# A change to a kernel

A Trainium2 kernel in raw Bass. Each change is traced through the code before it is run; then its result is given, and at the end why.

## The inputs

From the reference program:

~~~python
kernel_name = 'mk_dlrm_tower_d1_rec_r8_40e70d'
~~~

The reference program's inputs, by name, type and shape:

~~~text
r_bottom_output: float32 [512, 128]
ids: int32 [512, 26]
tbl_0: float32 [1000, 128]
tbl_1: float32 [125000, 128]
tbl_2: float32 [12500, 128]
tbl_3: float32 [1250, 128]
tbl_4: float32 [1000, 128]
tbl_5: float32 [1000, 128]
tbl_6: float32 [1250, 128]
tbl_7: float32 [1000, 128]
tbl_8: float32 [12500, 128]
tbl_9: float32 [1250, 128]
tbl_10: float32 [12500, 128]
tbl_11: float32 [12500, 128]
tbl_12: float32 [1250, 128]
tbl_13: float32 [1250, 128]
tbl_14: float32 [1250, 128]
tbl_15: float32 [1000, 128]
tbl_16: float32 [1000, 128]
tbl_17: float32 [1000, 128]
tbl_18: float32 [12500, 128]
tbl_19: float32 [12500, 128]
tbl_20: float32 [12500, 128]
tbl_21: float32 [1000, 128]
tbl_22: float32 [1000, 128]
tbl_23: float32 [1000, 128]
tbl_24: float32 [1000, 128]
tbl_25: float32 [1000, 128]
W_top1: float32 [479, 512]
b_top1: float32 [512]
W_top2: float32 [512, 256]
b_top2: float32 [256]
W_top3: float32 [256, 1]
~~~

## The kernel

This version passes the check below.

~~~python
from contextlib import ExitStack
import concourse.bass as bass
from concourse import mybir
F32 = mybir.dt.float32
F32R = mybir.dt.float32r
I32 = mybir.dt.int32
ALU = mybir.AluOpType
ACT = mybir.ActivationFunctionType
P = 128
BATCH = 512
TILES = BATCH // P
D = 128
TABLE_ROWS = [1000, 125000, 12500, 1250, 1000, 1000, 1250, 1000, 12500, 1250, 12500, 12500, 1250,
              1250, 1250, 1000, 1000, 1000, 12500, 12500, 12500, 1000, 1000, 1000, 1000, 1000]
TABLES = len(TABLE_ROWS)
FEATURES = TABLES + 1
HIDDEN1, HIDDEN2 = 512, 256
ROWS, CHUNKS = 1000, 8
SPREAD = ROWS // CHUNKS
ONE_HOT = [f for f in range(TABLES) if TABLE_ROWS[f] == ROWS][:8]
GATHERED = [f for f in range(TABLES) if f not in ONE_HOT]
POSITIONS = [0] + [f + 1 for f in ONE_HOT] + [f + 1 for f in GATHERED]
FIRST_GATHERED = 1 + len(ONE_HOT)
PER_FILL = 4
GROUPS = [range(i, min(i + PER_FILL, len(GATHERED))) for i in range(0, len(GATHERED), PER_FILL)]
CLASSES = 4
CLASS = P // CLASSES
Z_CHUNKS = -(-FEATURES // CLASSES)
FILL_BANKS = 3
W1_CHUNKS = Z_CHUNKS + 1
W1_PIECE = 2
W1_PIECES = W1_CHUNKS // W1_PIECE
BY_SCALAR = (CHUNKS - 1,)
HALF = P // 2
def order_of_work():
    g = [[("group", t, k) for k in range(len(GROUPS))] for t in range(TILES)]
    look_ups = [("one_hot", n) for n in range(len(ONE_HOT))]
    gram, layer1, turn, layer2, layer3 = ([(kind, t) for t in range(TILES)] for kind in STAGES)
    items = [("bottom",), look_ups[0]]
    early = g[0] + g[1][:-2]
    for n, look_up in enumerate(look_ups[1:]):
        items += [look_up] + early[n:n + 1]
    items += early[len(look_ups) - 1:]
    items += [gram[0]] + g[1][-2:] + [gram[1], layer1[0], g[2][0], turn[0], layer1[1], layer2[0], g[2][1], turn[1],
                                      layer3[0], g[2][2], layer2[1]] + g[2][3:]
    items += [gram[2], layer3[1]] + g[3][:-1] + [layer1[2], g[3][-1], gram[3], turn[2], layer2[2], layer3[2]]
    return items + [layer1[3], turn[3], layer2[3], layer3[3]]
STAGES = ("gram", "layer1", "turn", "layer2", "layer3")
WORK = order_of_work()
FILLS = [w for w in WORK if w[0] in ("bottom", "one_hot", "group", "turn")]
def emptied_by(n):
    return 1 if n < FILLS.index(("one_hot", len(ONE_HOT) - 1)) else n % 2
def fills_of(engine, before):
    return sum(emptied_by(n) == engine for n in range(before))
W1_AFTER = [FILLS.index(("one_hot", len(ONE_HOT) - 3)) + i for i in range(W1_PIECES)]
def looked_up(n):
    return FILLS.index(("one_hot", n)) + 1
def build(nc, bottom, ids, ids_by_table, tables, w1, w2, b2, w3, out):
    with ExitStack() as ctx:
        def sb(name, shape, dt=F32):
            return ctx.enter_context(nc.sbuf_tensor(name, shape, dt))
        def ps(name, shape):
            return ctx.enter_context(nc.psum_tensor(name, shape, F32))
        def sem(name):
            return ctx.enter_context(nc.semaphore(name))
        ids_sb = sb("ids_sb", [P, TILES, TABLES], I32)
        bottom_sb = sb("bottom_sb", [P, TILES, D])
        rows_sb = sb("rows_sb", [P, 2, len(GATHERED), D])
        feat = sb("feat", [P, BATCH, FEATURES])
        z = sb("z", [P, Z_CHUNKS, P])
        z_hi = sb("z_hi", [P, Z_CHUNKS, P], F32R)
        z_lo = sb("z_lo", [P, Z_CHUNKS, P], F32R)
        bottom_hi = sb("bottom_hi", [P, BATCH], F32R)
        bottom_lo = sb("bottom_lo", [P, BATCH], F32R)
        w1_sb = sb("w1_sb", [P, 2, W1_PIECE, HIDDEN1])
        w1_hi = sb("w1_hi", [P, W1_CHUNKS, HIDDEN1], F32R)
        w1_lo = sb("w1_lo", [P, W1_CHUNKS, HIDDEN1], F32R)
        w2_sb = sb("w2_sb", [P, HIDDEN1 // P, HIDDEN2])
        w3_sb = sb("w3_sb", [P, HIDDEN2 // P])
        b2_sb = sb("b2_sb", [P, HIDDEN2 // P])
        h1 = sb("h1", [P, HIDDEN1])
        h1_turned = sb("h1_turned", [P, HIDDEN1 // P, P])
        h2 = sb("h2", [P, HIDDEN2 // P, P])
        y_sb = sb("y_sb", [P, TILES])
        identity = sb("identity", [P, P])
        row_number_i = sb("row_number_i", [P, CHUNKS], I32)
        row_number = sb("row_number", [P, CHUNKS])
        minus_row = sb("minus_row", [P, CHUNKS])
        one = sb("one", [P, 1])
        distance = sb("distance", [P, BATCH])
        ids_bc = sb("ids_bc", [P, 2, BATCH], I32)
        table_sb = sb("table_sb", [P, 2, CHUNKS, D])
        table_hi = sb("table_hi", [P, 2, CHUNKS, D], F32R)
        table_lo = sb("table_lo", [P, 2, CHUNKS, D], F32R)
        one_hot = sb("one_hot", [P, 2, CHUNKS, BATCH], F32R)
        fill_ps = [ps(f"fill_ps{i}", [P, BATCH]) for i in range(FILL_BANKS)]
        gram_ps = ps("gram_ps", [P, CLASS, CLASS])
        h1_ps = [ps(f"h1_ps{i}", [P, HIDDEN1]) for i in range(2)]
        last_ps = ps("last_ps", [P, BATCH])
        h2_ps = [last_ps[:, mb * P:(mb + 1) * P] for mb in range(HIDDEN2 // P)]
        y_ps = last_ps[:, HIDDEN2:HIDDEN2 + TILES]
        ids_loaded = sem("ids_loaded")
        bottom_loaded = sem("bottom_loaded")
        table_loaded = [sem(f"table_loaded{i}") for i in range(2)]
        weights_loaded = sem("weights_loaded")
        w1_loaded = [sem(f"w1_loaded{i}") for i in range(2)]
        w1_hi_ready = sem("w1_hi_ready")
        w1_lo_ready = sem("w1_lo_ready")
        bottom_hi_ready = sem("bottom_hi_ready")
        bottom_lo_ready = sem("bottom_lo_ready")
        gathered = [[sem(f"gathered{t}_{k}") for k in range(len(GROUPS))] for t in range(TILES)]
        cleared = sem("cleared")
        identity_ready = sem("identity_ready")
        iota_ready = sem("iota_ready")
        one_ready = sem("one_ready")
        row_number_ready = sem("row_number_ready")
        minus_row_ready = sem("minus_row_ready")
        hi_ready = sem("hi_ready")
        lo_ready = sem("lo_ready")
        one_hot_ready = sem("one_hot_ready")
        one_hot_chunk_ready = sem("one_hot_chunk_ready")
        distance_ready = sem("distance_ready")
        z_preset = sem("z_preset")
        filled = sem("filled")
        emptied = [sem("emptied_by_vector"), sem("emptied_by_scalar")]
        gram_done = sem("gram_done")
        z_ready = [sem("z_ready_vector"), sem("z_ready_scalar")]
        z_hi_ready = sem("z_hi_ready")
        z_lo_ready = sem("z_lo_ready")
        layer1_done = sem("layer1_done")
        h1_ready = [sem("h1_ready_vector"), sem("h1_ready_scalar")]
        layer2_done = sem("layer2_done")
        h2_ready = [sem("h2_ready_vector"), sem("h2_ready_scalar")]
        layer3_done = sem("layer3_done")
        y_ready = sem("y_ready")
        stored = sem("stored")
        block = ctx.enter_context(nc.Block())
        @block.sync
        def _(sp):
            sp.dma_start(ids_sb[:], ids.rearrange("(p t) f -> p t f", t=TILES)).then_inc(ids_loaded, 16)
            def load_table(n):
                f = ONE_HOT[n]
                sp.dma_start(ids_bc[:, n % 2], ids_by_table[f:f + 1, :].to_broadcast([P, BATCH])).then_inc(table_loaded[n % 2], 16)
                src = tables[f].rearrange("(p c) d -> p c d", c=CHUNKS)
                most = SPREAD // 16 * 16
                sp.dma_start(table_sb[0:most, n % 2], src[0:most]).then_inc(table_loaded[n % 2], 16)
                sp.dma_start(table_sb[most:SPREAD, n % 2], src[most:SPREAD]).then_inc(table_loaded[n % 2], 16)
            def load_w1(i):
                sp.dma_start(w1_sb[:, i % 2], w1[:, i * W1_PIECE:(i + 1) * W1_PIECE]).then_inc(w1_loaded[i % 2], 16)
            load_table(0)
            sp.dma_start(bottom_sb[:], bottom.rearrange("(p t) d -> p t d", t=TILES)).then_inc(bottom_loaded, 16)
            load_table(1)
            load_w1(0)
            load_w1(1)
            for n in range(2, len(ONE_HOT)):
                sp.wait_ge(lo_ready, n - 1)
                sp.wait_ge(one_hot_chunk_ready, len(BY_SCALAR) * (n - 1))
                load_table(n)
            for i in range(2, W1_PIECES):
                sp.wait_ge(w1_lo_ready, i - 1)
                load_w1(i)
            sp.dma_start(w2_sb[:], w2.rearrange("(c p) m -> p c m", p=P)).then_inc(weights_loaded, 16)
            sp.dma_start(w3_sb[:], w3.rearrange("(p c) o -> p (c o)", p=P)).then_inc(weights_loaded, 16)
            sp.dma_start(b2_sb[:], b2.rearrange("(p c) -> p c", p=P)).then_inc(weights_loaded, 16)
            sp.wait_ge(y_ready, 1)
            sp.dma_start(out.rearrange("(p t) o -> p (t o)", t=TILES), y_sb[:]).then_inc(stored, 16)
            sp.wait_ge(stored, 16)
        @block.gpsimd
        def _(pool):
            pool.memset(identity[:], 0.0).then_inc(cleared, 1)
            pool.iota(row_number_i[:], pattern=[[1, CHUNKS]], base=0, channel_multiplier=CHUNKS).then_inc(iota_ready, 1)
            pool.wait_ge(cleared, 1)
            pool.affine_select(out=identity[:], in_=identity[:], compare_op=ALU.not_equal, fill=1.0, base=0,
                               pattern=[[-1, P]], channel_multiplier=1).then_inc(identity_ready, 1)
            pool.memset(one[:], 1.0).then_inc(one_ready, 1)
            pool.wait_ge(ids_loaded, 16)
            for t in range(TILES):
                for k, group in enumerate(GROUPS):
                    if t >= 2:
                        pool.wait_ge(filled, FILLS.index(("group", t - 2, k)) + 1)
                    for i in group:
                        f = GATHERED[i]
                        pool.indirect_dma_start(
                            rows_sb[:, t % 2, i, :], None, tables[f],
                            bass.IndirectOffsetOnAxis(ap=ids_sb[:, t, f:f + 1], axis=0),
                        ).then_inc(gathered[t][k], 16)
        def copy_on(engine):
            return nc.vector.tensor_copy if engine == 0 else nc.scalar.copy
        def empty_fill(eng, engine, n):
            bank = fill_ps[n % FILL_BANKS]
            eng.wait_ge(filled, n + 1)
            item = FILLS[n]
            if item[0] == "bottom":
                src = bank[:].rearrange("d (t p) -> d p t", t=TILES)
                dst = feat[:, :, 0].rearrange("d (p t) -> d p t", t=TILES)
                nc.scalar.copy(bottom_hi[:], bank[:]).then_inc(bottom_hi_ready, 1)
            elif item[0] == "one_hot":
                src, dst = bank[:], feat[:, :, 1 + item[1]]
            elif item[0] == "turn":
                src, dst = bank[:], h1_turned[:].rearrange("n b p -> n (b p)")
            else:
                _, t, k = item
                count, first = len(GROUPS[k]), FIRST_GATHERED + GROUPS[k][0]
                src = bank[:, 0:count * P].rearrange("d (i p) -> d p i", i=count)
                dst = feat[:, t::TILES, first:first + count]
            copy_on(engine)(dst, src).then_inc(emptied[engine], 1)
        def empty_gram(eng, engine, t):
            eng.wait_ge(gram_done, t + 1)
            if t >= 1:
                eng.wait_ge(z_hi_ready, t)
                eng.wait_ge(z_lo_ready, t)
            for j in range(CLASSES):
                if j // 2 != engine:
                    continue
                for c in range(CLASSES):
                    chunks = len(range(c, FEATURES, CLASSES))
                    src = gram_ps[CLASS * j:CLASS * j + FEATURES, :, c:FEATURES:CLASSES]
                    dst = z[CLASS * c:CLASS * c + FEATURES, 0:chunks, CLASS * j:CLASS * (j + 1)]
                    last = copy_on(engine)(dst, src.rearrange("f s g -> f g s"))
            last.then_inc(z_ready[engine], 1)
        @block.vector
        def _(dve):
            nc.vector.memset(z[:], 1.0).then_inc(z_preset, 1)
            dve.wait_ge(iota_ready, 1)
            nc.vector.tensor_copy(row_number[:], row_number_i[:]).then_inc(row_number_ready, 1)
            dve.wait_ge(row_number_ready, 1)
            def make_one_hot(n):
                dve.wait_ge(table_loaded[n % 2], 48 * (n // 2 + 1))
                if n >= 2:
                    dve.wait_ge(filled, looked_up(n - 2))
                for c in (c for c in range(CHUNKS) if c not in BY_SCALAR):
                    last = nc.vector.tensor_scalar(one_hot[0:SPREAD, n % 2, c], ids_bc[0:SPREAD, n % 2],
                                                   row_number[0:SPREAD, c:c + 1], None, ALU.is_equal)
                last.then_inc(one_hot_ready, 1)
                dve.wait_ge(hi_ready, n + 1)
                nc.vector.tensor_tensor(table_lo[0:SPREAD, n % 2], table_sb[0:SPREAD, n % 2],
                                        table_hi[0:SPREAD, n % 2].bitcast(F32), ALU.subtract).then_inc(lo_ready, 1)
            def split_w1(i):
                dve.wait_ge(w1_hi_ready, i + 1)
                nc.vector.tensor_tensor(w1_lo[:, i * W1_PIECE:(i + 1) * W1_PIECE], w1_sb[:, i % 2],
                                        w1_hi[:, i * W1_PIECE:(i + 1) * W1_PIECE].bitcast(F32),
                                        ALU.subtract).then_inc(w1_lo_ready, 1)
            make_one_hot(0)
            make_one_hot(1)
            for item in WORK:
                if item in FILLS:
                    n = FILLS.index(item)
                    if emptied_by(n) == 0:
                        empty_fill(dve, 0, n)
                    if item[0] == "bottom":
                        dve.wait_ge(emptied[1], 1)
                        nc.vector.tensor_tensor(bottom_lo[:].rearrange("d (t p) -> d t p", t=TILES),
                                                feat[:, :, 0].rearrange("d (p t) -> d t p", t=TILES),
                                                bottom_hi[:].bitcast(F32).rearrange("d (t p) -> d t p", t=TILES),
                                                ALU.subtract).then_inc(bottom_lo_ready, 1)
                    if item[0] == "one_hot" and item[1] + 2 < len(ONE_HOT):
                        make_one_hot(item[1] + 2)
                    if n in W1_AFTER:
                        split_w1(W1_AFTER.index(n))
                elif item[0] == "gram":
                    t = item[1]
                    if t == 0:
                        dve.wait_ge(z_preset, 1)
                    empty_gram(dve, 0, t)
                    dve.wait_ge(z_hi_ready, t + 1)
                    nc.vector.tensor_tensor(z_lo[:], z[:], z_hi[:].bitcast(F32), ALU.subtract).then_inc(z_lo_ready, 1)
                elif item[0] == "layer1":
                    t = item[1]
                    dve.wait_ge(layer1_done, t + 1)
                    nc.vector.tensor_scalar_max(h1[0:HALF], h1_ps[t % 2][0:HALF], 0.0).then_inc(h1_ready[0], 1)
                elif item[0] == "layer2":
                    dve.wait_ge(layer2_done, item[1] + 1)
                    for mb in range(HIDDEN2 // P):
                        last = nc.vector.tensor_scalar(h2[0:HALF, mb], h2_ps[mb][0:HALF], b2_sb[0:HALF, mb:mb + 1], 0.0,
                                                       ALU.add, ALU.max)
                    last.then_inc(h2_ready[0], 1)
            dve.wait_ge(layer3_done, 1)
            nc.vector.tensor_copy(y_sb[:], y_ps).then_inc(y_ready, 1)
        @block.scalar
        def _(act):
            def split_table(n):
                act.wait_ge(table_loaded[n % 2], 48 * (n // 2 + 1))
                if n >= 2:
                    act.wait_ge(filled, looked_up(n - 2))
                nc.scalar.copy(table_hi[0:SPREAD, n % 2], table_sb[0:SPREAD, n % 2]).then_inc(hi_ready, 1)
                for at, c in enumerate(BY_SCALAR):
                    done = n * len(BY_SCALAR) + at
                    if done:
                        act.wait_ge(one_hot_chunk_ready, done)
                    nc.scalar.activation(distance[0:SPREAD], ids_bc[0:SPREAD, n % 2], ACT.Abs,
                                         bias=minus_row[0:SPREAD, c:c + 1]).then_inc(distance_ready, 1)
                    act.wait_ge(distance_ready, done + 1)
                    nc.scalar.activation(one_hot[0:SPREAD, n % 2, c], distance[0:SPREAD], ACT.Relu,
                                         bias=one[0:SPREAD], scale=-1.0).then_inc(one_hot_chunk_ready, 1)
            def split_w1(i):
                act.wait_ge(w1_loaded[i % 2], 16 * (i // 2 + 1))
                nc.scalar.copy(w1_hi[:, i * W1_PIECE:(i + 1) * W1_PIECE], w1_sb[:, i % 2]).then_inc(w1_hi_ready, 1)
            act.wait_ge(row_number_ready, 1)
            nc.scalar.mul(minus_row[:], row_number[:], -1.0).then_inc(minus_row_ready, 1)
            act.wait_ge(minus_row_ready, 1)
            act.wait_ge(one_ready, 1)
            split_table(0)
            split_table(1)
            for item in WORK:
                if item in FILLS:
                    n = FILLS.index(item)
                    if emptied_by(n) == 1:
                        empty_fill(act, 1, n)
                    if item[0] == "one_hot" and item[1] + 2 < len(ONE_HOT):
                        split_table(item[1] + 2)
                    if n in W1_AFTER:
                        split_w1(W1_AFTER.index(n))
                elif item[0] == "gram":
                    t = item[1]
                    if t == 0:
                        act.wait_ge(z_preset, 1)
                    empty_gram(act, 1, t)
                    act.wait_ge(z_ready[0], t + 1)
                    act.wait_ge(z_ready[1], t + 1)
                    if t >= 1:
                        act.wait_ge(layer1_done, t)
                    nc.scalar.copy(z_hi[:], z[:]).then_inc(z_hi_ready, 1)
                elif item[0] == "layer1":
                    t = item[1]
                    act.wait_ge(layer1_done, t + 1)
                    nc.scalar.activation(h1[HALF:P], h1_ps[t % 2][HALF:P], ACT.Relu).then_inc(h1_ready[1], 1)
                elif item[0] == "layer2":
                    act.wait_ge(layer2_done, item[1] + 1)
                    for mb in range(HIDDEN2 // P):
                        last = nc.scalar.activation(h2[HALF:P, mb], h2_ps[mb][HALF:P], ACT.Relu, bias=b2_sb[HALF:P, mb:mb + 1])
                    last.then_inc(h2_ready[1], 1)
        @block.tensor
        def _(pe):
            def bank_free(n):
                m = n - FILL_BANKS
                if m >= 0:
                    pe.wait_ge(emptied[emptied_by(m)], fills_of(emptied_by(m), m + 1))
            def all_emptied(n):
                for engine in (0, 1):
                    pe.wait_ge(emptied[engine], fills_of(engine, n))
            def fill(n):
                item = FILLS[n]
                bank = fill_ps[n % FILL_BANKS]
                bank_free(n)
                if item[0] == "bottom":
                    pe.wait_ge(identity_ready, 1)
                    pe.wait_ge(bottom_loaded, 16)
                    for t in range(TILES):
                        last = nc.tensor.transpose(bank[:, t * P:(t + 1) * P], bottom_sb[:, t], identity[:])
                    last.then_inc(filled, 1)
                elif item[0] == "group":
                    _, t, k = item
                    pe.wait_ge(gathered[t][k], 16 * len(GROUPS[k]))
                    for at, i in enumerate(GROUPS[k]):
                        last = nc.tensor.transpose(bank[:, at * P:(at + 1) * P], rows_sb[:, t % 2, i], identity[:])
                    last.then_inc(filled, 1)
                elif item[0] == "turn":
                    for engine in (0, 1):
                        pe.wait_ge(h1_ready[engine], item[1] + 1)
                    for nb in range(HIDDEN1 // P):
                        last = nc.tensor.transpose(bank[:, nb * P:(nb + 1) * P], h1[:, nb * P:(nb + 1) * P], identity[:])
                    last.then_inc(filled, 1)
                else:
                    m = item[1]
                    pe.wait_ge(one_hot_ready, m + 1)
                    pe.wait_ge(one_hot_chunk_ready, len(BY_SCALAR) * (m + 1))
                    pe.wait_ge(lo_ready, m + 1)
                    for c in range(CHUNKS):
                        for part in (table_hi, table_lo):
                            last = nc.tensor.matmul(bank[:], part[0:SPREAD, m % 2, c], one_hot[0:SPREAD, m % 2, c],
                                                    start=(c == 0 and part is table_hi),
                                                    stop=(c == CHUNKS - 1 and part is table_lo))
                    last.then_inc(filled, 1)
            def gram(t, fills_before):
                all_emptied(fills_before)
                if t >= 1:
                    for engine in (0, 1):
                        pe.wait_ge(z_ready[engine], t)
                for s in range(CLASS):
                    for j in range(CLASSES):
                        e = feat[:, TILES * (CLASS * j + s) + t, :]
                        last = nc.tensor.matmul(gram_ps[CLASS * j:CLASS * j + FEATURES, s, 0:FEATURES], e, e,
                                                start=True, stop=True)
                last.then_inc(gram_done, 1)
            def layer1(t):
                into = h1_ps[t % 2]
                if t == 0:
                    pe.wait_ge(bottom_lo_ready, 1)
                    pe.wait_ge(w1_lo_ready, W1_PIECES)
                if t >= 2:
                    for engine in (0, 1):
                        pe.wait_ge(h1_ready[engine], t - 1)
                tile = slice(t * P, (t + 1) * P)
                for x, w in ((bottom_hi, w1_hi), (bottom_hi, w1_lo), (bottom_lo, w1_hi)):
                    nc.tensor.matmul(into[:], x[:, tile], w[:, Z_CHUNKS],
                                     start=(x is bottom_hi and w is w1_hi), stop=False)
                pe.wait_ge(z_hi_ready, t + 1)
                for g in range(Z_CHUNKS):
                    nc.tensor.matmul(into[:], z_hi[:, g], w1_hi[:, g], start=False, stop=False)
                    nc.tensor.matmul(into[:], z_hi[:, g], w1_lo[:, g], start=False, stop=False)
                pe.wait_ge(z_lo_ready, t + 1)
                for g in range(Z_CHUNKS):
                    last = nc.tensor.matmul(into[:], z_lo[:, g], w1_hi[:, g], start=False, stop=(g == Z_CHUNKS - 1))
                last.then_inc(layer1_done, 1)
            def layer2(t, fills_before):
                if t == 0:
                    pe.wait_ge(weights_loaded, 16 * 3)
                all_emptied(fills_before)
                for mb in range(HIDDEN2 // P):
                    for nb in range(HIDDEN1 // P):
                        last = nc.tensor.matmul(h2_ps[mb], w2_sb[:, nb, mb::HIDDEN2 // P], h1_turned[:, nb],
                                                start=(nb == 0), stop=(nb == HIDDEN1 // P - 1))
                last.then_inc(layer2_done, 1)
            def layer3(t):
                for engine in (0, 1):
                    pe.wait_ge(h2_ready[engine], t + 1)
                for mb in range(HIDDEN2 // P):
                    last = nc.tensor.matmul(y_ps[:, t:t + 1], h2[:, mb], w3_sb[:, mb:mb + 1],
                                            start=(mb == 0), stop=(mb == HIDDEN2 // P - 1))
                if t == TILES - 1:
                    last.then_inc(layer3_done, 1)
            fills = 0
            for item in WORK:
                if item in FILLS:
                    fill(fills)
                    fills += 1
                elif item[0] == "gram":
                    gram(item[1], fills)
                elif item[0] == "layer1":
                    layer1(item[1])
                elif item[0] == "layer2":
                    layer2(item[1], fills)
                else:
                    layer3(item[1])
def kernel(**inputs):
    import numpy as np
    import concourse.bacc as bacc
    from concourse.bass_utils import run_bass_kernel_spmd
    nc = bacc.Bacc("TRN2", target_bir_lowering=False, num_devices=1)
    arrays = {}
    def give(name, a):
        a = np.ascontiguousarray(a)
        arrays[name] = a
        return nc.dram_tensor(name, a.shape, mybir.dt.from_np(a.dtype), kind="ExternalInput").ap()
    w1 = np.asarray(inputs["W_top1"])
    pair = np.zeros((FEATURES, FEATURES), np.int64)
    pair[np.triu_indices(FEATURES, k=1)] = np.arange(FEATURES * (FEATURES - 1) // 2)
    pairs = np.zeros((P, W1_CHUNKS, HIDDEN1), w1.dtype)
    for j in range(FEATURES):
        for i in range(j):
            lo, hi = sorted((POSITIONS[i], POSITIONS[j]))
            pairs[CLASS * (j % CLASSES) + i, j // CLASSES] = w1[pair[lo, hi]]
    pairs[FEATURES, 0] = np.asarray(inputs["b_top1"])
    pairs[:, Z_CHUNKS] = w1[w1.shape[0] - D:]
    ids = np.asarray(inputs["ids"])
    out = nc.dram_tensor("y", (BATCH, 1), F32, kind="ExternalOutput").ap()
    build(nc, give("bottom", inputs["r_bottom_output"]), give("ids", ids), give("ids_by_table", ids.T),
          [give(f"tbl_{f}", inputs[f"tbl_{f}"]) for f in range(TABLES)], give("w1", pairs),
          give("w2", inputs["W_top2"]), give("b2", inputs["b_top2"]), give("w3", inputs["W_top3"]), out)
    return run_bass_kernel_spmd(nc, [arrays], core_ids=[0]).results[0]["y"]
~~~

## The check

Each version is built for the chip and then run in the instruction-level simulator with its race detector on. The run must end, and the outputs must be finite and agree with the reference within bounds. A version can fail by a data race, a semaphore race, a deadlock, NaN or inf, wrong values, a read of memory that it has not written, or a refusal by the build. The simulator fills memory that was never written with NaN and refuses most reads of bytes that still belong to an earlier tile. The race detector takes semaphore waits and drains, with what follows from them, as order. Queue order serves between TensorE's matmuls and transposes, except in the row-tile case below; on another engine it does not order a compute instruction's write after an earlier compute instruction's read, whatever the distance. It also counts as data races, when nothing orders them, two engines on one PSUM bank and 32-partition quadrant, reads included; two matmuls from different row tiles of one tiling mode into one bank and quadrant; and two Pool instructions in which different Q7 cores both read or both write the same 16 partitions, the cores being counted from each operand's start partition. A wait on an engine's compute instruction covers its earlier compute instructions. Most reads of SBUF or PSUM bytes last written under another tensor's name are refused, padding included.

## Change 1, to the kernel above

~~~diff
--- before.py
+++ after.py
@@ -24,6 +24,7 @@
 PER_FILL = 4
 GROUPS = [range(i, min(i + PER_FILL, len(GATHERED))) for i in range(0, len(GATHERED), PER_FILL)]
 CLASSES = 4
+ROUNDS = 2
 CLASS = P // CLASSES
 Z_CHUNKS = -(-FEATURES // CLASSES)
 FILL_BANKS = 3
@@ -41,9 +42,9 @@
     for n, look_up in enumerate(look_ups[1:]):
         items += [look_up] + early[n:n + 1]
     items += early[len(look_ups) - 1:]
-    items += [gram[0]] + g[1][-2:] + [gram[1], layer1[0], g[2][0], turn[0], layer1[1], layer2[0], g[2][1], turn[1],
-                                      layer3[0], g[2][2], layer2[1]] + g[2][3:]
-    items += [gram[2], layer3[1]] + g[3][:-1] + [layer1[2], g[3][-1], gram[3], turn[2], layer2[2], layer3[2]]
+    items += [gram[0]] + g[1][-2:] + [gram[1], g[2][0], layer1[0], g[2][1], g[2][2]] + g[2][3:] + [gram[2], layer1[1], turn[0], turn[1]]
+    items += [layer2[0], g[3][0], layer2[1], g[3][1], layer3[0], layer1[2], layer3[1]] + g[3][2:-1]
+    items += [turn[2], layer2[2], g[3][-1], gram[3], layer3[2]]
     return items + [layer1[3], turn[3], layer2[3], layer3[3]]
 STAGES = ("gram", "layer1", "turn", "layer2", "layer3")
 WORK = order_of_work()
@@ -52,7 +53,8 @@
     return 1 if n < FILLS.index(("one_hot", len(ONE_HOT) - 1)) else n % 2
 def fills_of(engine, before):
     return sum(emptied_by(n) == engine for n in range(before))
-W1_AFTER = [FILLS.index(("one_hot", len(ONE_HOT) - 3)) + i for i in range(W1_PIECES)]
+BEFORE_GRAM = sum(w in FILLS for w in WORK[:WORK.index(("gram", 0))])
+W1_AFTER = [FILLS.index(("one_hot", len(ONE_HOT) - 2)), FILLS.index(("one_hot", len(ONE_HOT) - 1)), BEFORE_GRAM - 2, BEFORE_GRAM - 1]
 def looked_up(n):
     return FILLS.index(("one_hot", n)) + 1
 def build(nc, bottom, ids, ids_by_table, tables, w1, w2, b2, w3, out):
@@ -67,20 +69,19 @@
         bottom_sb = sb("bottom_sb", [P, TILES, D])
         rows_sb = sb("rows_sb", [P, 2, len(GATHERED), D])
         feat = sb("feat", [P, BATCH, FEATURES])
-        z = sb("z", [P, Z_CHUNKS, P])
-        z_hi = sb("z_hi", [P, Z_CHUNKS, P], F32R)
-        z_lo = sb("z_lo", [P, Z_CHUNKS, P], F32R)
+        z = sb("z", [P, Z_CHUNKS, CLASSES, ROUNDS, CLASS // ROUNDS])
+        z_hi = sb("z_hi", [P, 2, Z_CHUNKS, P], F32R)
+        z_lo = sb("z_lo", [P, 2, Z_CHUNKS, P], F32R)
         bottom_hi = sb("bottom_hi", [P, BATCH], F32R)
         bottom_lo = sb("bottom_lo", [P, BATCH], F32R)
-        w1_sb = sb("w1_sb", [P, 2, W1_PIECE, HIDDEN1])
         w1_hi = sb("w1_hi", [P, W1_CHUNKS, HIDDEN1], F32R)
         w1_lo = sb("w1_lo", [P, W1_CHUNKS, HIDDEN1], F32R)
         w2_sb = sb("w2_sb", [P, HIDDEN1 // P, HIDDEN2])
         w3_sb = sb("w3_sb", [P, HIDDEN2 // P])
         b2_sb = sb("b2_sb", [P, HIDDEN2 // P])
-        h1 = sb("h1", [P, HIDDEN1])
-        h1_turned = sb("h1_turned", [P, HIDDEN1 // P, P])
-        h2 = sb("h2", [P, HIDDEN2 // P, P])
+        h1 = sb("h1", [P, 2, HIDDEN1])
+        h1_turned = sb("h1_turned", [P, 2, HIDDEN1 // P, P])
+        h2 = sb("h2", [P, 2, HIDDEN2 // P, P])
         y_sb = sb("y_sb", [P, TILES])
         identity = sb("identity", [P, P])
         row_number_i = sb("row_number_i", [P, CHUNKS], I32)
@@ -135,6 +136,8 @@
         y_ready = sem("y_ready")
         stored = sem("stored")
         block = ctx.enter_context(nc.Block())
+        def w1_piece(i):
+            return table_sb[:, (len(ONE_HOT) + i) % 2].rearrange("p c d -> p (c d)").rearrange("p (g n) -> p g n", g=W1_PIECE)
         @block.sync
         def _(sp):
             sp.dma_start(ids_sb[:], ids.rearrange("(p t) f -> p t f", t=TILES)).then_inc(ids_loaded, 16)
@@ -146,18 +149,19 @@
                 sp.dma_start(table_sb[0:most, n % 2], src[0:most]).then_inc(table_loaded[n % 2], 16)
                 sp.dma_start(table_sb[most:SPREAD, n % 2], src[most:SPREAD]).then_inc(table_loaded[n % 2], 16)
             def load_w1(i):
-                sp.dma_start(w1_sb[:, i % 2], w1[:, i * W1_PIECE:(i + 1) * W1_PIECE]).then_inc(w1_loaded[i % 2], 16)
+                sp.dma_start(w1_piece(i), w1[:, i * W1_PIECE:(i + 1) * W1_PIECE]).then_inc(w1_loaded[i % 2], 16)
             load_table(0)
             sp.dma_start(bottom_sb[:], bottom.rearrange("(p t) d -> p t d", t=TILES)).then_inc(bottom_loaded, 16)
             load_table(1)
-            load_w1(0)
-            load_w1(1)
             for n in range(2, len(ONE_HOT)):
                 sp.wait_ge(lo_ready, n - 1)
                 sp.wait_ge(one_hot_chunk_ready, len(BY_SCALAR) * (n - 1))
                 load_table(n)
-            for i in range(2, W1_PIECES):
-                sp.wait_ge(w1_lo_ready, i - 1)
+            for i in range(W1_PIECES):
+                if i < 2:
+                    sp.wait_ge(lo_ready, len(ONE_HOT) + i - 1)
+                else:
+                    sp.wait_ge(w1_lo_ready, i - 1)
                 load_w1(i)
             sp.dma_start(w2_sb[:], w2.rearrange("(c p) m -> p c m", p=P)).then_inc(weights_loaded, 16)
             sp.dma_start(w3_sb[:], w3.rearrange("(p c) o -> p (c o)", p=P)).then_inc(weights_loaded, 16)
@@ -197,27 +201,30 @@
             elif item[0] == "one_hot":
                 src, dst = bank[:], feat[:, :, 1 + item[1]]
             elif item[0] == "turn":
-                src, dst = bank[:], h1_turned[:].rearrange("n b p -> n (b p)")
+                src, dst = bank[:], h1_turned[:, item[1] % 2].rearrange("n b p -> n (b p)")
             else:
                 _, t, k = item
                 count, first = len(GROUPS[k]), FIRST_GATHERED + GROUPS[k][0]
                 src = bank[:, 0:count * P].rearrange("d (i p) -> d p i", i=count)
                 dst = feat[:, t::TILES, first:first + count]
             copy_on(engine)(dst, src).then_inc(emptied[engine], 1)
-        def empty_gram(eng, engine, t):
-            eng.wait_ge(gram_done, t + 1)
+        def empty_gram(eng, engine, t, r):
+            eng.wait_ge(gram_done, ROUNDS * t + r + 1)
             if t >= 1:
-                eng.wait_ge(z_hi_ready, t)
-                eng.wait_ge(z_lo_ready, t)
+                eng.wait_ge(z_hi_ready, ROUNDS * (t - 1) + r + 1)
+                eng.wait_ge(z_lo_ready, ROUNDS * (t - 1) + r + 1)
+            samples = slice(r * CLASS // ROUNDS, (r + 1) * CLASS // ROUNDS)
             for j in range(CLASSES):
                 if j // 2 != engine:
                     continue
                 for c in range(CLASSES):
                     chunks = len(range(c, FEATURES, CLASSES))
-                    src = gram_ps[CLASS * j:CLASS * j + FEATURES, :, c:FEATURES:CLASSES]
-                    dst = z[CLASS * c:CLASS * c + FEATURES, 0:chunks, CLASS * j:CLASS * (j + 1)]
+                    src = gram_ps[CLASS * j:CLASS * j + FEATURES, samples, c:FEATURES:CLASSES]
+                    dst = z[CLASS * c:CLASS * c + FEATURES, 0:chunks, j, r]
                     last = copy_on(engine)(dst, src.rearrange("f s g -> f g s"))
             last.then_inc(z_ready[engine], 1)
+        def round_of(tensor, r):
+            return tensor.rearrange("k c (j r s) -> k c j r s", j=CLASSES, r=ROUNDS)[:, :, :, r]
         @block.vector
         def _(dve):
             nc.vector.memset(z[:], 1.0).then_inc(z_preset, 1)
@@ -237,7 +244,7 @@
                                         table_hi[0:SPREAD, n % 2].bitcast(F32), ALU.subtract).then_inc(lo_ready, 1)
             def split_w1(i):
                 dve.wait_ge(w1_hi_ready, i + 1)
-                nc.vector.tensor_tensor(w1_lo[:, i * W1_PIECE:(i + 1) * W1_PIECE], w1_sb[:, i % 2],
+                nc.vector.tensor_tensor(w1_lo[:, i * W1_PIECE:(i + 1) * W1_PIECE], w1_piece(i),
                                         w1_hi[:, i * W1_PIECE:(i + 1) * W1_PIECE].bitcast(F32),
                                         ALU.subtract).then_inc(w1_lo_ready, 1)
             make_one_hot(0)
@@ -261,17 +268,20 @@
                     t = item[1]
                     if t == 0:
                         dve.wait_ge(z_preset, 1)
-                    empty_gram(dve, 0, t)
-                    dve.wait_ge(z_hi_ready, t + 1)
-                    nc.vector.tensor_tensor(z_lo[:], z[:], z_hi[:].bitcast(F32), ALU.subtract).then_inc(z_lo_ready, 1)
+                    for r in range(ROUNDS):
+                        empty_gram(dve, 0, t, r)
+                    for r in range(ROUNDS):
+                        dve.wait_ge(z_hi_ready, ROUNDS * t + r + 1)
+                        nc.vector.tensor_tensor(round_of(z_lo[:, t % 2], r), z[:, :, :, r], round_of(z_hi[:, t % 2].bitcast(F32), r),
+                                                ALU.subtract).then_inc(z_lo_ready, 1)
                 elif item[0] == "layer1":
                     t = item[1]
                     dve.wait_ge(layer1_done, t + 1)
-                    nc.vector.tensor_scalar_max(h1[0:HALF], h1_ps[t % 2][0:HALF], 0.0).then_inc(h1_ready[0], 1)
+                    nc.vector.tensor_scalar_max(h1[0:HALF, t % 2], h1_ps[t % 2][0:HALF], 0.0).then_inc(h1_ready[0], 1)
                 elif item[0] == "layer2":
                     dve.wait_ge(layer2_done, item[1] + 1)
                     for mb in range(HIDDEN2 // P):
-                        last = nc.vector.tensor_scalar(h2[0:HALF, mb], h2_ps[mb][0:HALF], b2_sb[0:HALF, mb:mb + 1], 0.0,
+                        last = nc.vector.tensor_scalar(h2[0:HALF, item[1] % 2, mb], h2_ps[mb][0:HALF], b2_sb[0:HALF, mb:mb + 1], 0.0,
                                                        ALU.add, ALU.max)
                     last.then_inc(h2_ready[0], 1)
             dve.wait_ge(layer3_done, 1)
@@ -294,7 +304,7 @@
                                          bias=one[0:SPREAD], scale=-1.0).then_inc(one_hot_chunk_ready, 1)
             def split_w1(i):
                 act.wait_ge(w1_loaded[i % 2], 16 * (i // 2 + 1))
-                nc.scalar.copy(w1_hi[:, i * W1_PIECE:(i + 1) * W1_PIECE], w1_sb[:, i % 2]).then_inc(w1_hi_ready, 1)
+                nc.scalar.copy(w1_hi[:, i * W1_PIECE:(i + 1) * W1_PIECE], w1_piece(i)).then_inc(w1_hi_ready, 1)
             act.wait_ge(row_number_ready, 1)
             nc.scalar.mul(minus_row[:], row_number[:], -1.0).then_inc(minus_row_ready, 1)
             act.wait_ge(minus_row_ready, 1)
@@ -314,20 +324,21 @@
                     t = item[1]
                     if t == 0:
                         act.wait_ge(z_preset, 1)
-                    empty_gram(act, 1, t)
-                    act.wait_ge(z_ready[0], t + 1)
-                    act.wait_ge(z_ready[1], t + 1)
-                    if t >= 1:
-                        act.wait_ge(layer1_done, t)
-                    nc.scalar.copy(z_hi[:], z[:]).then_inc(z_hi_ready, 1)
+                    for r in range(ROUNDS):
+                        empty_gram(act, 1, t, r)
+                        act.wait_ge(z_ready[0], ROUNDS * t + r + 1)
+                        act.wait_ge(z_ready[1], ROUNDS * t + r + 1)
+                        if t >= 2:
+                            act.wait_ge(layer1_done, t - 1)
+                        nc.scalar.copy(round_of(z_hi[:, t % 2], r), z[:, :, :, r]).then_inc(z_hi_ready, 1)
                 elif item[0] == "layer1":
                     t = item[1]
                     act.wait_ge(layer1_done, t + 1)
-                    nc.scalar.activation(h1[HALF:P], h1_ps[t % 2][HALF:P], ACT.Relu).then_inc(h1_ready[1], 1)
+                    nc.scalar.activation(h1[HALF:P, t % 2], h1_ps[t % 2][HALF:P], ACT.Relu).then_inc(h1_ready[1], 1)
                 elif item[0] == "layer2":
                     act.wait_ge(layer2_done, item[1] + 1)
                     for mb in range(HIDDEN2 // P):
-                        last = nc.scalar.activation(h2[HALF:P, mb], h2_ps[mb][HALF:P], ACT.Relu, bias=b2_sb[HALF:P, mb:mb + 1])
+                        last = nc.scalar.activation(h2[HALF:P, item[1] % 2, mb], h2_ps[mb][HALF:P], ACT.Relu, bias=b2_sb[HALF:P, mb:mb + 1])
                     last.then_inc(h2_ready[1], 1)
         @block.tensor
         def _(pe):
@@ -358,7 +369,7 @@
                     for engine in (0, 1):
                         pe.wait_ge(h1_ready[engine], item[1] + 1)
                     for nb in range(HIDDEN1 // P):
-                        last = nc.tensor.transpose(bank[:, nb * P:(nb + 1) * P], h1[:, nb * P:(nb + 1) * P], identity[:])
+                        last = nc.tensor.transpose(bank[:, nb * P:(nb + 1) * P], h1[:, item[1] % 2, nb * P:(nb + 1) * P], identity[:])
                     last.then_inc(filled, 1)
                 else:
                     m = item[1]
@@ -373,15 +384,16 @@
                     last.then_inc(filled, 1)
             def gram(t, fills_before):
                 all_emptied(fills_before)
-                if t >= 1:
-                    for engine in (0, 1):
-                        pe.wait_ge(z_ready[engine], t)
-                for s in range(CLASS):
-                    for j in range(CLASSES):
-                        e = feat[:, TILES * (CLASS * j + s) + t, :]
-                        last = nc.tensor.matmul(gram_ps[CLASS * j:CLASS * j + FEATURES, s, 0:FEATURES], e, e,
-                                                start=True, stop=True)
-                last.then_inc(gram_done, 1)
+                for r in range(ROUNDS):
+                    if t >= 1:
+                        for engine in (0, 1):
+                            pe.wait_ge(z_ready[engine], ROUNDS * (t - 1) + r + 1)
+                    for s in range(r * CLASS // ROUNDS, (r + 1) * CLASS // ROUNDS):
+                        for j in range(CLASSES):
+                            e = feat[:, TILES * (CLASS * j + s) + t, :]
+                            last = nc.tensor.matmul(gram_ps[CLASS * j:CLASS * j + FEATURES, s, 0:FEATURES], e, e,
+                                                    start=True, stop=True)
+                    last.then_inc(gram_done, 1)
             def layer1(t):
                 into = h1_ps[t % 2]
                 if t == 0:
@@ -394,28 +406,31 @@
                 for x, w in ((bottom_hi, w1_hi), (bottom_hi, w1_lo), (bottom_lo, w1_hi)):
                     nc.tensor.matmul(into[:], x[:, tile], w[:, Z_CHUNKS],
                                      start=(x is bottom_hi and w is w1_hi), stop=False)
-                pe.wait_ge(z_hi_ready, t + 1)
+                pe.wait_ge(z_hi_ready, ROUNDS * (t + 1))
                 for g in range(Z_CHUNKS):
-                    nc.tensor.matmul(into[:], z_hi[:, g], w1_hi[:, g], start=False, stop=False)
-                    nc.tensor.matmul(into[:], z_hi[:, g], w1_lo[:, g], start=False, stop=False)
-                pe.wait_ge(z_lo_ready, t + 1)
+                    nc.tensor.matmul(into[:], z_hi[:, t % 2, g], w1_hi[:, g], start=False, stop=False)
+                    nc.tensor.matmul(into[:], z_hi[:, t % 2, g], w1_lo[:, g], start=False, stop=False)
+                pe.wait_ge(z_lo_ready, ROUNDS * (t + 1))
                 for g in range(Z_CHUNKS):
-                    last = nc.tensor.matmul(into[:], z_lo[:, g], w1_hi[:, g], start=False, stop=(g == Z_CHUNKS - 1))
+                    last = nc.tensor.matmul(into[:], z_lo[:, t % 2, g], w1_hi[:, g], start=False, stop=(g == Z_CHUNKS - 1))
                 last.then_inc(layer1_done, 1)
             def layer2(t, fills_before):
                 if t == 0:
                     pe.wait_ge(weights_loaded, 16 * 3)
                 all_emptied(fills_before)
+                if t >= 1:
+                    for engine in (0, 1):
+                        pe.wait_ge(h2_ready[engine], t)
                 for mb in range(HIDDEN2 // P):
                     for nb in range(HIDDEN1 // P):
-                        last = nc.tensor.matmul(h2_ps[mb], w2_sb[:, nb, mb::HIDDEN2 // P], h1_turned[:, nb],
+                        last = nc.tensor.matmul(h2_ps[mb], w2_sb[:, nb, mb::HIDDEN2 // P], h1_turned[:, t % 2, nb],
                                                 start=(nb == 0), stop=(nb == HIDDEN1 // P - 1))
                 last.then_inc(layer2_done, 1)
             def layer3(t):
                 for engine in (0, 1):
                     pe.wait_ge(h2_ready[engine], t + 1)
                 for mb in range(HIDDEN2 // P):
-                    last = nc.tensor.matmul(y_ps[:, t:t + 1], h2[:, mb], w3_sb[:, mb:mb + 1],
+                    last = nc.tensor.matmul(y_ps[:, t:t + 1], h2[:, t % 2, mb], w3_sb[:, mb:mb + 1],
                                             start=(mb == 0), stop=(mb == HIDDEN2 // P - 1))
                 if t == TILES - 1:
                     last.then_inc(layer3_done, 1)
~~~

### Trace

1. Hunks in order.
- ROUNDS = 2 is new.
- `order_of_work` reorders the work after gram 0.
- W1_AFTER gets four new fill numbers, using BEFORE_GRAM.
- z becomes [P, 7, 4, 2, 16]. z_hi, z_lo, h1, h1_turned and h2 get two slots. w1_sb is removed.
- `w1_piece` places W1 pieces in table_sb, and the sync loop gates those loads on lo_ready and w1_lo_ready.
- `empty_gram` and `gram` run in two rounds, with new counts for gram_done, z_ready, z_hi_ready and z_lo_ready. `round_of` is new.
- The vector and scalar gram branches, layer1 and layer2 use slot t % 2.
- PE layer2 gains a wait on h2_ready >= t. layer3 reads slot t % 2.

2. Fill numbers. ONE_HOT has 8 tables and GATHERED has 18, giving 5 groups. The fills are bottom 0, one_hot 0 at 1, one_hot 1 at 2, and so on to one_hot 6 at 12, one_hot 7 at 14, and groups at 15 and 16. BEFORE_GRAM is 17, so W1_AFTER = [12, 14, 15, 16], four values for W1_PIECES = 4. The later fills are g1[3] 17, g1[4] 18, g2[0..4] 19 to 23, turn0 24, turn1 25, g3[0] 26, g3[1] 27, g3[2] 28, g3[3] 29, turn2 30, g3[4] 31, turn3 32.

3. Does a W1 load overwrite a table still in use? Piece 0 goes to slot 0, last used by table 6. `sp.wait_ge(lo_ready, len(ONE_HOT) + i - 1)` is lo_ready >= 7, raised by table 6's subtract, which itself waited for hi_ready 7. Piece 1 waits for 8. Piece 2 waits for w1_lo_ready 1 and piece 3 for 2, so the earlier piece in the same slot has been read by both engines. A slot holds 8 × 128 = 1024 floats, and a piece 2 × 512 = 1024. All 128 partitions are written by the load before they are read, under the name table_sb. Closed.

4. Can those waits hang? lo_ready 7 and 8 come from `make_one_hot(6)` and `make_one_hot(7)`, run after fills 8 and 10. The first split is after fill 12. Piece 2 is split after fill 15, and its load needs only the split after fill 12. Piece 3 needs the split after fill 14. No cycle.

5. Gram rounds. gram_ps is 32 × 32 × 4 = 4096 bytes, two banks; samples 0 to 15 fill bank 0 exactly and 16 to 31 bank 1. Does PE's round 1 collide with readers of round 0? They use different banks. For the next tile, round r waits z_ready >= 2(t-1)+r+1 on both engines, which is the evacuation of that same round. For t=1, r=0 that is 1; for t=3, r=1 it is 6. Vector reads quadrants 0 and 1, Scalar 2 and 3, so they do not meet either.

6. z and its halves. z may be overwritten for (t, r) only after z_hi_ready and z_lo_ready reach 2(t-1)+r+1, the reads of the same round. The copy's src is [27, 16, chunks] turned to [27, chunks, 16], matching `z[..., 0:chunks, j, r]`. The whole z was preset to 1.0, so the padding and bias row are defined. `round_of` yields [P, 7, 4, 16], as does `z[:, :, :, r]`; the c and j steps, 128 and 32, even merge into 28 runs. Three free dimensions fit the three 3-D patterns that the Trainium skill ("DVE: scalar operands, raw-bit mode, write accounting and state across instructions") names for a tensor-tensor instruction.

7. z_hi slot t % 2 was last read by layer1(t-2). `act.wait_ge(layer1_done, t - 1)` for t >= 2 covers it, and Vector's z_lo write follows z_hi_ready from after that wait. layer1 waits for 2(t+1) on both halves. At gram 2 the wait is for layer1_done 1, and layer1[0] is ahead of gram[2] on PE; at gram 3 it is 2, and layer1[1] is ahead too. No hang.

8. h1 and h1_turned. Slot 0 of h1 is rewritten after layer1[2]; its reader turn0 precedes layer1[2] on PE, and the layer1_done wait covers earlier PE instructions. turn1 precedes layer1[3]. h1_turned slot 0 is rewritten after turn2, which follows layer2[0]; slot 1 after turn3, which follows layer2[1]. h2 slot 0 is rewritten after layer2[2], behind layer3[0], and slot 1 after layer2[3], behind layer3[1]. These SBUF slots hold.

9. last_ps. `last_ps = ps("last_ps", [P, BATCH])` is 512 floats, 2048 bytes: one bank. h2_ps takes columns 0 to 255 and y_ps columns 256 to 259 of that bank. Does the new layer2 wait protect h2_ps? `pe.wait_ge(h2_ready[engine], t)` makes layer2[1] wait until layer2[0]'s result has been read. That access is ordered.

10. Does layer3 stay clear of readers of that bank? The new order is layer2[0], g3[0], layer2[1], g3[1], layer3[0]. At t=0 layer3 executes `pe.wait_ge(h2_ready[engine], t + 1)`, that is h2_ready >= 1, already satisfied before layer2[1] began. Its matmul writes `y_ps[:, 0:1]` on all 128 partitions of last_ps. Meanwhile layer2[1] has raised layer2_done to 2, on which Vector reads `h2_ps[mb][0:HALF]` and Scalar `h2_ps[mb][HALF:P]`, the same bank, quadrants 0-1 and 2-3. Those reads raise h2_ready to 2, and layer3[0] does not wait for 2.

11. Could fill 27, between layer2[1] and layer3[0], supply the order? It calls `bank_free(27)`, so m = 24, a turn0 evacuation on Scalar that comes before layer2[1] in WORK. Its other wait is gathered[3][1], from Pool, which depends on an old filled count. Neither follows the h2 reads. Nothing else stands between them, so the PE write and the two engines' reads are unordered. In the earlier order layer3[0] came before layer2[1] on PE, and each later layer2 sat behind a layer3 that waited for the current h2.

12. Disjoint columns do not excuse this. The PSUM skill page states that a TensorE write and a ScalarE or VectorE read on one bank and quadrant collide even at disjoint columns, and the check counts that as a data race.

13. Other layer3 places. layer3[1] waits for h2_ready 2, the latest layer2 at that point; layer3[2] and layer3[3] likewise wait for the most recent result. Only layer3[0] is exposed.

14. Weighing. Loads, rounds and double slots are ordered, and no build refusal or cycle appears. The one fault is the PSUM bank conflict on last_ps between layer3[0] and the evacuation of layer2[1]; no wait orders it on any schedule. The forecast is a data race.

Verdict before the run: it fails with a data race (chance of passing: 5 in 100).

### Result

The version failed with a data race.

~~~text
PsumBankConflict: PSUM bank conflict (core 0): DVE READ(last_ps) and the earlier PE WRITE(last_ps) both use PSUM bank 7, partitions 0-31, and nothing orders them: the earlier instruction is PE instruction #652 and engine DVE is only synchronized with PE instructions through #646.
Prior Instruction I-1586 :  PE Matmult out=[dt.float32@last_ps_set+256:[[512, 128], [1, 1]]] in=[dt.float32@w3_sb_set+1:[[2, 128], [1, 1]], dt.float32@h2_set+128:[[512, 128], [1, 128]]] start_tensor_calc=False stop_tensor_calc=True tile_size=(128, 128) tile_position=(0, 0) 
Current Instruction I-539 : DVE TensorScalarPtr wait:S[layer2_done]>=2 out=[dt.float32@h2_set+256:[[512, 64], [1, 128]]] in=[dt.float32@last_ps_set:[[512, 64], [1, 128]], dt.float32@b2_sb_set:[[2, 64], [1, 1]], 0] op0=AluOpType.add reverse0=False op1=AluOpType.max reverse1=False apply_transpose=False is_tensor_scalar_addr=False is_scalar_tensor_tensor=False is_tensor_tensor_scan=False negate_second_output=False 
~~~

## Trying a fix

Step 10 found it. PE #652 is `layer3(0)`'s second matmul (`last_ps` column 256, `h2` slot 0); the DVE read fills `h2_set+256`, slot 1, for `layer2[1]`. DVE's `layer2_done` wait reaches only #646. `layer3` must wait for every `layer2` already issued.

~~~diff
--- before.py
+++ after.py
@@ -429,5 +429,5 @@
             def layer3(t):
                 for engine in (0, 1):
-                    pe.wait_ge(h2_ready[engine], t + 1)
+                    pe.wait_ge(h2_ready[engine], sum(w[0] == "layer2" for w in WORK[:WORK.index(("layer3", t))]))
                 for mb in range(HIDDEN2 // P):
                     last = nc.tensor.matmul(y_ps[:, t:t + 1], h2[:, t % 2, mb], w3_sb[:, mb:mb + 1],
~~~

The counts become 2, 2, 3 and 4, so `layer3(0)` writes bank 7 only after both engines have read `layer2[1]`; the others keep their counts. Vector and Scalar reach `layer2[1]` in `WORK` before fill 27 and `layer3[0]`, so the wait closes no cycle. No later `h2_ready` increment can come before it, since `layer2[2]` is issued afterwards. No memory is added. A second fault hidden behind this one is the remaining risk. Chance of passing: 91 in 100.

The patched version passed the check.

The run confirms that with `h2_ready` counts of 2, 2, 3 and 4 the check passes; the patched version was not run on a chip. The patch cures the fault and keeps the new order and the double slots. It gives up the overlap of `layer3[0]` with the evacuation of `layer2[1]`, which was the fault itself. `order_of_work` is another place to mend: `layer3[0]` before `layer2[1]`, as in the kernel before the change. One run does not test Vector's and Scalar's waits apart.

## Why change 1 failed

By the check's rule, two engines on one PSUM bank and quadrant need an order even when their columns differ. Before the change the order of work supplied it, since PE met each `layer3`, with its wait for the newest `h2`, before the next `layer2`.

On a chip, not run, the PSUM page says such overlap raises PSUM_COLLISION and a colliding read mostly returns wrong data, so harm is possible whenever the two coincide.

The trace in hindsight. Steps 10 and 11 decided it.

Step 11 has one false detail: "m = 24, a turn0 evacuation on Scalar". `emptied_by(24)` takes `n % 2` = 0, which is Vector. The conclusion survives, because Vector evacuates turn0 before its layer2[1] work.

The run names only the DVE reader; by the code, Scalar's reads of the upper partitions were exposed in the same way, and the patched wait covers both engines. The patched version leaves the table, gram and h1 orderings of steps 3 to 8 as they were, and its simulator pass supports them. The check found no second fault behind this one.

To carry over. When a reorder moves a PE stage past another that shares its PSUM bank and quadrant, check that a semaphore wait, or what follows from one, still orders it against every other engine's access to that bank and quadrant, the newest reads included, even when the columns differ; double-buffering the SBUF result does not separate the bank.
